# Attention pipeline of the AdaLN block: last query tile moved to other PSUM banks, and the transpose, rank and front work reordered on TensorE, ScalarE and VectorE

A Trainium2 kernel in raw Bass, reviewed for correctness before it was run.

## The reference

~~~python
import numpy as np
import jax
import jax.numpy as jnp
def _softmax(x, axis=-1):
    return jax.nn.softmax(x, axis=axis)
def _gelu(x):
    return jax.nn.gelu(x, approximate=True)
def _silu(x):
    return jax.nn.silu(x)
def _sigmoid(x):
    return jax.nn.sigmoid(x)
def _layernorm(x, axis=-1, eps=1e-05):
    m = jnp.mean(x, axis=axis, keepdims=True)
    v = jnp.var(x, axis=axis, keepdims=True)
    return (x - m) / jnp.sqrt(v + eps)
def _scatter_add(tgt, idx, src, axis=0):
    return tgt.at[idx].add(src)
def _segment_sum(src, seg, n):
    return jax.ops.segment_sum(src, seg, n)
kernel_name = 'mk_adaln_d1_jaxref_r4_8c4886'
def setup_inputs(seed: int=0):
    np.random.seed(seed)
    _w = jnp.asarray
    def _L0_attn_setup():
        import jax, jax.numpy as jnp
        import numpy as np
        B, S, D = (4, 512, 256)
        key = jax.random.key(seed)
        k1, k2 = jax.random.split(key)
        x = jax.random.normal(k1, (B, S, D), dtype=jnp.float32)
        W = jax.random.normal(k2, (2 * D, D), dtype=jnp.float32) * 0.02
        return {'x': x, 'W': W}
    _L0_attn_in = _L0_attn_setup()
    def _L0_ffn_setup():
        import jax, jax.numpy as jnp
        import numpy as np
        H = 256
        I = 128
        E = 32
        TOP_K = 6
        N_GROUP = 8
        TOPK_GROUP = 4
        SCALE = 2.5
        N_SHARED = 2
        SI = I * N_SHARED
        B, S = (2, 256)
        key = jax.random.key(seed)
        ks = jax.random.split(key, 8)
        x = jax.random.normal(ks[0], (B, S, H), jnp.float32)
        gate_weight = jax.random.normal(ks[1], (E, H), jnp.float32) * 0.02
        e_score_correction_bias = jax.random.normal(ks[2], (E,), jnp.float32) * 0.01
        experts_gate_up = jax.random.normal(ks[3], (E, 2 * I, H), jnp.float32) * 0.02
        experts_down = jax.random.normal(ks[4], (E, H, I), jnp.float32) * 0.02
        shared_gate_w = jax.random.normal(ks[5], (SI, H), jnp.float32) * 0.02
        shared_up_w = jax.random.normal(ks[6], (SI, H), jnp.float32) * 0.02
        shared_down_w = jax.random.normal(ks[7], (H, SI), jnp.float32) * 0.02
        return {'x': x, 'gate_weight': gate_weight, 'e_score_correction_bias': e_score_correction_bias, 'experts_gate_up': experts_gate_up, 'experts_down': experts_down, 'shared_gate_w': shared_gate_w, 'shared_up_w': shared_up_w, 'shared_down_w': shared_down_w}
    _L0_ffn_in = _L0_ffn_setup()
    _L0_c = _w((lambda *s: np.random.randn(*s).astype(np.float32) * 0.05)(8, 256))
    _L0_wmod = _w((lambda *s: np.random.randn(*s).astype(np.float32) * 0.05)(256, 6 * 256) * 256 ** (-0.5))
    _d = {'L0_attn_x': _L0_attn_in['x'], 'L0_attn_W': _L0_attn_in['W'], 'L0_ffn_gate_weight': _L0_ffn_in['gate_weight'], 'L0_ffn_e_score_correction_bias': _L0_ffn_in['e_score_correction_bias'], 'L0_ffn_experts_gate_up': _L0_ffn_in['experts_gate_up'], 'L0_ffn_experts_down': _L0_ffn_in['experts_down'], 'L0_ffn_shared_gate_w': _L0_ffn_in['shared_gate_w'], 'L0_ffn_shared_up_w': _L0_ffn_in['shared_up_w'], 'L0_ffn_shared_down_w': _L0_ffn_in['shared_down_w'], 'L0_c': _L0_c, 'L0_wmod': _L0_wmod}
    _x0 = _d['L0_attn_x']
    _d['L0_attn_x'] = jax.random.normal(jax.random.fold_in(jax.random.key(seed), 1), (8, 512, 256), dtype=_x0.dtype)
    del _x0
    return _d
def reference(L0_attn_x, L0_attn_W, L0_ffn_gate_weight, L0_ffn_e_score_correction_bias, L0_ffn_experts_gate_up, L0_ffn_experts_down, L0_ffn_shared_gate_w, L0_ffn_shared_up_w, L0_ffn_shared_down_w, L0_c, L0_wmod):
    def _L0_attn_ref(x, W):
        import jax, jax.numpy as jnp
        import numpy as np
        B, S, D = (4, 512, 256)
        d = x.shape[-1]
        kv = x @ W.T
        K, V = (kv[..., :d], kv[..., d:])
        n = x.shape[-2]
        causal = jnp.tril(jnp.ones((n, n), dtype=bool))
        mask = jnp.where(causal, jnp.float32(0.0), -jnp.inf).astype(x.dtype)
        scores = jnp.einsum('bqd,bkd->bqk', x, K) + mask
        attn = jax.nn.softmax(scores, axis=-1)
        return x + jnp.einsum('bqk,bkd->bqd', attn, V)
    def _L0_ffn_ref(x, gate_weight, e_score_correction_bias, experts_gate_up, experts_down, shared_gate_w, shared_up_w, shared_down_w):
        import jax, jax.numpy as jnp
        import numpy as np
        H = 256
        I = 128
        E = 32
        TOP_K = 6
        N_GROUP = 8
        TOPK_GROUP = 4
        SCALE = 2.5
        N_SHARED = 2
        SI = I * N_SHARED
        B, S = (2, 256)
        b, s, h = x.shape
        xf = x.reshape(-1, h)
        T = xf.shape[0]
        logits = xf.astype(jnp.float32) @ gate_weight.astype(jnp.float32).T
        scores = jax.nn.sigmoid(logits)
        sfc = scores + e_score_correction_bias[None, :]
        gs = E // N_GROUP
        group_scores = sfc.reshape(T, N_GROUP, gs).max(axis=-1)
        _, gidx = jax.lax.top_k(group_scores, TOPK_GROUP)
        gmask = jnp.zeros((T, N_GROUP), bool).at[jnp.arange(T)[:, None], gidx].set(True)
        smask = jnp.repeat(gmask, gs, axis=1)
        masked = jnp.where(smask, sfc, 0.0)
        _, topk_idx = jax.lax.top_k(masked, TOP_K)
        tw = jnp.take_along_axis(scores, topk_idx, axis=1)
        tw = tw / (tw.sum(-1, keepdims=True) + 1e-20)
        tw = (tw * SCALE).astype(xf.dtype)
        combine = jnp.zeros((T, E), xf.dtype).at[jnp.arange(T)[:, None], topk_idx].add(tw)
        def expert_step(acc, inp):
            gu, dn, c = inp
            g = xf @ gu[:I].T
            u = xf @ gu[I:].T
            o = jax.nn.silu(g) * u @ dn.T
            return (acc + c[:, None] * o, None)
        routed, _ = jax.lax.scan(expert_step, jnp.zeros_like(xf), (experts_gate_up, experts_down, combine.T))
        sh = jax.nn.silu(xf @ shared_gate_w.T) * (xf @ shared_up_w.T)
        shared_out = sh @ shared_down_w.T
        return (routed + shared_out).reshape(b, s, h)
    x = L0_attn_x
    mod = (_silu(L0_c) @ L0_wmod).reshape(L0_c.shape[0], 6, 1, -1)
    sa, ca, ga, sb, cb, gb = (mod[:, 0], mod[:, 1], mod[:, 2], mod[:, 3], mod[:, 4], mod[:, 5])
    ga = (2 * (ga >= 0) - 1) * jnp.maximum(jnp.abs(ga), 0.25)
    gb = (2 * (gb >= 0) - 1) * jnp.maximum(jnp.abs(gb), 0.25)
    h = _layernorm(x, axis=-1) * (1 + ca) + sa
    x = x + ga * _L0_attn_ref(h, L0_attn_W)
    h = _layernorm(x, axis=-1) * (1 + cb) + sb
    x = x + gb * _L0_ffn_ref(h, L0_ffn_gate_weight, L0_ffn_e_score_correction_bias, L0_ffn_experts_gate_up, L0_ffn_experts_down, L0_ffn_shared_gate_w, L0_ffn_shared_up_w, L0_ffn_shared_down_w)
    return x
_drawn_inputs = setup_inputs
def setup_inputs(seed=0):
    import zlib
    import numpy as np
    out = dict(_drawn_inputs(seed))
    spreads = {}
    factors = {'L0_ffn_gate_weight': 8.0,
     'L0_ffn_e_score_correction_bias': 8.0,
     'L0_ffn_experts_gate_up': 8.0,
     'L0_ffn_experts_down': 8.0,
     'L0_ffn_shared_gate_w': 8.0,
     'L0_ffn_shared_up_w': 8.0,
     'L0_ffn_shared_down_w': 8.0}
    for name, (base, spread) in spreads.items():
        noise = np.random.default_rng([zlib.crc32(name.encode()), seed]).standard_normal(out[name].shape)
        drawn = base * np.exp(spread * noise) if base else spread * noise
        out[name] = jnp.asarray(drawn.astype(out[name].dtype))
    for name, factor in factors.items():
        out[name] = (out[name] * factor).astype(out[name].dtype)
    return out
~~~

## The kernel before

This version passed the check below.

Parts that the change does not touch are left out, as marked.

~~~python
from contextlib import ExitStack
import concourse.bass as bass
from concourse import mybir
P = 128
ALU = mybir.AluOpType
ACT = mybir.ActivationFunctionType
AX = mybir.AxisListType
F32 = mybir.dt.float32
BF16 = mybir.dt.bfloat16
I32 = mybir.dt.int32
U32 = mybir.dt.uint32
LN_EPS = 1e-5
MIN_GATE = 0.25
MASKED = -1e30
N_GROUP, TOPK_GROUP, TOP_K, ROUTE_SCALE = 8, 4, 6, 2.5
SA, CA, GA, SB, CB, GB = range(6)
RSQRT_SEED = 0x5F3759DF
NEWTON = 3
XG = 8
YT = 8
def build_adaln_block(nc, x, wT, gateT, bias, guT, dnT, sguT, sdnT, cT, wmod, out):
    B, S, D = x.shape
    E = gateT.shape[1]
    I = dnT.shape[1]
    SI = sdnT.shape[0]
    KD = D // P
    KI = SI // P
    NT = S // P
    T = B * S
    NM = 6 * D
    EG = E // N_GROUP
    CAP = T + P
    ROWS = E * CAP + P
    ROW = D + 3 * TOP_K
    BLOCKS = T * TOP_K // P + E
    NH = -(-BLOCKS // P)
    with ExitStack() as ctx:
        def sb(name, shape, dt=F32):
            return ctx.enter_context(nc.sbuf_tensor(name, shape, dt))
        def sem(name):
            return ctx.enter_context(nc.semaphore(name))
# ... lines 42 to 44 left out
        sgu_s = sb("sgu_s", [P, KD, 2 * SI])
        sdn_s = sb("sdn_s", [P, KI, D])
        gb_all = sb("gb_all", [P, B, D])
        ident = sb("ident", [P, P])
# ... lines 49 to 61 left out
        def early(free, parts=P):
            view = dn_s[:].rearrange("p e d -> p (e d)")[0:parts, taken[0]:taken[0] + free]
            taken[0] += free
            return view
        wT_s = early(KD * 2 * D).rearrange("p (k n) -> p k n", k=KD)
        mod = early(NM, B)
        sign = early(2 * D, B).rearrange("p (j d) -> p j d", j=2)
        u = [early(D) for t in range(NT)]
        t1 = early(D)
        t2 = [early(D) for n in (0, 1)]
        probs = [early(S) for p in (0, 1)]
        pT_s = [early(NT * P) for p in (0, 1)]
        gateT_s = sb("gateT_s", [P, KD, E])
        bias_s = sb("bias_s", [P, 1, E])
# ... lines 76 to 87 left out
        KT = sb("KT", [P, KD, S])
        V = sb("V", [P, NT, D])
        h2T = sb("h2T", [P, KD, S])
        negmax = sb("negmax", [P, NT])
        rowsum = sb("rowsum", [P, NT])
        rinv = sb("rinv", [P, NT])
        th = sb("th", [P, S])
        sh = sb("sh", [P, KI, S])
        esig = sb("esig", [P, NT, E])
        scores = sb("scores", [P, NT, E])
# ... lines 98 to 143 left out
        mod_dram = nc.dram_tensor("mod_dram", [B, NM], F32)
        sorted_dram = nc.dram_tensor("sorted_dram", [ROWS, ROW], F32)
        y_dram = nc.dram_tensor("y_dram", [T * TOP_K, D], F32)
        expert_dram = nc.dram_tensor("expert_dram", [NH * P], I32)
        start_dram = nc.dram_tensor("start_dram", [NH * P], I32)
        expert_f_dram = nc.dram_tensor("expert_f_dram", [NH * P], F32)
        bank = [ctx.enter_context(nc.psum_tensor(f"bank{i}", [P, 512], F32)) for i in range(8)]
# ... lines 151 to 184 left out
        probs_turned = sem("probs_turned")
        pT_ready = sem("pT_ready")
        attended = sem("attended")
        o_scaled = sem("o_scaled")
        x2_ready = sem("x2_ready")
        h2_ready = sem("h2_ready")
# ... lines 191 to 197 left out
        rank_read = sem("rank_read")
        pos_ready = sem("pos_ready")
        scattered = [sem("scattered0"), sem("scattered1")]
        share_mm = sem("share_mm")
        tanh_ready = sem("tanh_ready")
        share_hidden = sem("share_hidden")
        share_down = sem("share_down")
        share_added = sem("share_added")
        table_steps = sem("table_steps")
        blocks_ready = sem("blocks_ready")
        blocks_turned = sem("blocks_turned")
        blocksT_ready = sem("blocksT_ready")
        cum_mm = sem("cum_mm")
        table_ready = sem("table_ready")
        table_stored = sem("table_stored")
        table_loaded = sem("table_loaded")
        base_ready = sem("base_ready")
        padded = sem("padded")
        xg_loaded = [sem(f"xg_loaded{n}") for n in range(XG)]
        xg_turned = sem("xg_turned")
        xgT_ready = sem("xgT_ready")
        gu_mm = sem("gu_mm")
        silu_ready = sem("silu_ready")
        hs_ready = sem("hs_ready")
        hs_turned = sem("hs_turned")
        hsT_ready = sem("hsT_ready")
        y_mm = sem("y_mm")
        dest_steps = sem("dest_steps")
        dest_ready = sem("dest_ready")
        y_ready = sem("y_ready")
        y_scattered = [sem(f"y_scattered{n}") for n in range(XG)]
        y_loaded = [sem(f"y_loaded{k}") for k in range(YT)]
        halved = sem("halved")
        added = sem("added")
        summed = sem("summed")
        gated = sem("gated")
        out_ready = sem("out_ready")
        out_stored = sem("out_stored")
        waits_apart = sem("waits_apart")
        def apart(eng):
            eng.sem_inc(waits_apart, 1)
        def run_batches(eng, front, attention):
            front(0, 0, 0)
            attention(0, 0, 0, False, True)
            with eng.Fori(0, B // 2 - 2) as m:
                attention(2 * m + 1, m, 1, True, True)
                attention(2 * m + 2, m + 1, 0, True, True)
            for b in range(B - 3, B):
                attention(b, b // 2, b % 2, True, b < B - 1)
        def first_slot(b):
            return 0 if isinstance(b, int) and b == 0 else NT
        def chain(eng, steps, base):
            done = [0]
            def link(ins):
                done[0] += 1
                ins.then_inc(steps, 1)
                eng.wait_ge(steps, base + done[0])
            link.done = done
            return link
        def run_blocks(eng, stages, skew, begin_turn=None):
            deep = max(skew)
            def one(r, q, k):
                for stage, s in zip(stages, skew):
                    if isinstance(r, int) and not 0 <= r - s < BLOCKS:
                        continue
                    stage(r - s, q + (k - s) // XG, (k - s) % XG, k - s)
            begin_turn = begin_turn or (lambda q: None)
            begin_turn(0)
            for r in range(XG):
                one(r, 0, r)
            with eng.Fori(1, BLOCKS // XG) as q:
                begin_turn(q)
                for k in range(XG):
                    one(XG * q + k, q, k)
            if deep:
                begin_turn(BLOCKS // XG)
            for r in range(BLOCKS, BLOCKS + deep):
                one(r, BLOCKS // XG, r - BLOCKS)
        def tile_of(buf, b, i):
            return buf[:, bass.ds(NT * b + i, 1), :].rearrange("p a d -> p (a d)")
        yt_place = gu_s[:].rearrange("p k e n -> p (k e n)")
        yt = [yt_place[:, TOP_K * D * k:TOP_K * D * (k + 1)] for k in range(YT)]
        y3 = [t[:, 0:3 * D] for t in yt]
        y1 = [t[:, 3 * D:4 * D] for t in yt]
        yg = [t[:, 4 * D:5 * D] for t in yt]
        def run_tiles(eng, stages):
            with eng.Fori(0, B * NT // YT) as m:
                for k in range(YT + len(stages) - 1):
                    for s, stage in enumerate(stages):
                        if 0 <= k - s < YT:
                            stage(YT * m + k - s, m, k - s)
        def load_outputs(eng, n, k):
            src = y_dram[bass.ds(n * (P * TOP_K), P * TOP_K), :].rearrange("(p j) d -> p (j d)", j=TOP_K)
            eng.dma_start(yt[k], src).then_inc(y_loaded[k], 16)
        def store_tile(eng, n):
            eng.dma_start(out.rearrange("b s d -> (b s) d")[bass.ds(n * P, P), :], tile_of(xs, 0, n)
                          ).then_inc(out_stored, 16)
        def write_pads(eng, engine, half):
            eng.wait_ge(base_ready, 1)
# ... lines 297 to 366 left out
        def _(pool):
# ... lines 368 to 393 left out
            g.tensor_copy(ident_bf[:], ident[:]).then_inc(consts_ready, 1)
            def front(b, m, p):
                for t in range(NT):
                    pool.wait_ge(front_normal, NT * b + t + 1)
                    apart(pool)
                    g.tensor_tensor(h[p][:, t, :], u[t], bc[p][:, SA, :], ALU.add).then_inc(h_ready, 1)
            def scatter(b, p):
                pool.wait_ge(pos_ready, b + 1)
                apart(pool)
                for t in range(NT):
                    for j in range(TOP_K):
                        g.indirect_dma_start(
                            out=sorted_dram[:, :], out_offset=bass.IndirectOffsetOnAxis(
                                ap=pos[p][:, t, j:j + 1].bitcast(U32), axis=0),
                            in_=rows[p][:, t, :], in_offset=None).then_inc(scattered[p], 16)
            def attention(b, m, p, late, more):
                if more:
                    front(b + 1, None, 1 - p)
                if not (isinstance(b, int) and b < 2):
                    pool.wait_ge(scattered[p], 16 * NT * TOP_K * m)
# ... lines 414 to 418 left out
                if late:
                    scatter(b - 1, 1 - p)
            run_batches(pool, front, attention)
            scatter(B - 1, (B - 1) % 2)
            def scatter_outputs(i, q, n, at):
# ... lines 424 to 445 left out
            run_tiles(pool, [third, gate, add_x])
        @block.tensor
        def _(pe):
            mm = nc.tensor.matmul
            pe.wait_ge(silu_c_steps, 3)
            for c in range(NM // 512):
                for k in range(KD):
                    last = mm(bank[c][0:B, :], silu_c[:, k, :], wmod_s[:, k, 512 * c:512 * (c + 1)],
                              start=(k == 0), stop=(k == KD - 1))
            last.then_inc(mod_mm, 1)
            pe.wait_ge(consts_ready, 1)
            def front(b, m, p):
                pe.wait_ge(h_ready, NT * b + NT)
                if not (isinstance(b, int) and b < 2):
                    pe.wait_ge(share_added, b - 1)
                for k in range(KD):
                    for t in range(NT):
                        last = nc.tensor.transpose(bank[k][:, P * t:P * (t + 1)], h[p][:, t, P * k:P * (k + 1)],
                                                   ident[:])
                    last.then_inc(h_turned, 1)
                pe.wait_ge(hT_ready, KD * b + KD)
                if not (isinstance(b, int) and b < 2):
                    pe.wait_ge(rank_read, b - 1)
                for c in range(KD):
                    for k in range(KD):
                        last = mm(bank[2 + c][:], wT_s[:, k, P * c:P * (c + 1)], hT[:, k, :],
                                  start=(k == 0), stop=(k == KD - 1))
                    last.then_inc(kt_mm, 1)
                for t in range(NT):
                    if t % 2 == 0:
                        pe.wait_ge(KT_ready, KD * b + t // 2 + 1)
                    for k in range(KD):
                        last = mm(bank[2 + t // 2][:, D * (t % 2):D * (t % 2 + 1)], hT[:, k, P * t:P * (t + 1)],
                                  wT_s[:, k, D:2 * D], start=(k == 0), stop=(k == KD - 1))
                    if t % 2 == 1:
                        last.then_inc(v_mm, 1)
            def share(b, c):
                if c == 0:
                    pe.wait_ge(V_ready, 2 * (b + 1) + 2 if not (isinstance(b, int) and b == B - 1) else 2 * B)
                else:
                    pe.wait_ge(share_hidden, KI * b + c)
                for n in range(2):
                    for k in range(KD):
                        last = mm(bank[2 + n][:], sgu_s[:, k, SI * n + P * c:SI * n + P * (c + 1)], h2T[:, k, :],
                                  start=(k == 0), stop=(k == KD - 1))
                last.then_inc(share_mm, 1)
            def share_out(b):
                pe.wait_ge(share_hidden, KI * b + KI)
                for t in range(NT):
                    for c in range(KI):
                        last = mm(bank[t // 2][:, D * (t % 2):D * (t % 2 + 1)], sh[:, c, P * t:P * (t + 1)],
                                  sdn_s[:, c, :], start=(c == 0), stop=(c == KI - 1))
                last.then_inc(share_down, 1)
            def rank_of(b):
                pe.wait_ge(sel_ready, b + 1)
                flat = sel[:].rearrange("p t e -> p (t e)")
                mm(bank[2][:, 0:NT * E], earlier[:], flat, start=True, stop=False, skip_group_check=True)
                for t in range(1, NT):
                    mm(bank[2][:, E * t:E * NT], ones_bf[:], flat[:, 0:E * (NT - t)], start=False, stop=(t == NT - 1),
                       skip_group_check=True)
                for t in range(NT):
                    last = mm(bank[3][:, 0:E], ones_bf[:], sel[:, t, :], start=(t == 0), stop=(t == NT - 1))
                last.then_inc(rank_mm, 1)
            def score(b, i):
                keys = P * (i + 1)
                for k in range(KD):
                    mm(bank[4 + i % 2][:, 0:keys], hT[:, k, P * i:P * (i + 1)], KT[:, k, 0:keys],
                       start=(k == 0), stop=False)
                mm(bank[4 + i % 2][:, P * i:keys], ident_bf[:], causal[:], start=False, stop=True
                   ).then_inc(scored, 1)
            def attention(b, m, p, late, more):
                def turn(i):
                    pe.wait_ge(probs_ready, NT * b + i + 1)
                    for j in range(i + 1):
                        last = nc.tensor.transpose(bank[6][:, P * j:P * (j + 1)], probs[i % 2][:, P * j:P * (j + 1)],
                                                   ident[:])
                    last.then_inc(probs_turned, 1)
                def attend(i):
                    pe.wait_ge(pT_ready, NT * b + i + 1)
                    if i == 0:
                        pe.wait_ge(V_ready, 2 * b + 2)
                    else:
                        pe.wait_ge(o_scaled, NT * b + i)
                    for j in range(i + 1):
                        last = mm(bank[7][:, 0:D], pT_s[i % 2][:, P * j:P * (j + 1)], V[:, j, :], start=(j == 0),
                                  stop=(j == i))
                    last.then_inc(attended, 1)
                if not late:
                    score(b, 0)
                    score(b, 1)
                if late:
                    if isinstance(b, int) and b == 1 or not isinstance(b, int) or b:
                        pe.wait_ge(experts_loaded, 16 * (2 + KD))
                    share(b - 1, 0)
                turn(0)
                score(b, 2)
                attend(0)
                if late:
                    share(b - 1, 1)
                turn(1)
                score(b, 3)
                attend(1)
                if late:
                    share_out(b - 1)
                    rank_of(b - 1)
                turn(2)
                attend(2)
                turn(3)
                attend(3)
                if more:
                    front(b + 1, None, 1 - p)
                    score(b + 1, 0)
                    score(b + 1, 1)
                pe.wait_ge(h2_ready, NT * b + NT)
                if late and not more:
                    pe.wait_ge(share_added, b)
                for k in range(KD):
                    for t in range(NT):
                        last = nc.tensor.transpose(bank[k][:, P * t:P * (t + 1)], rows[p][:, t, P * k:P * (k + 1)],
                                                   ident[:])
                    last.then_inc(h2_turned, 1)
                pe.wait_ge(h2T_ready, KD * b + KD)
                for t in range(NT):
                    for k in range(KD):
                        last = mm(bank[7][:, E * t:E * (t + 1)], h2T[:, k, P * t:P * (t + 1)], gateT_s[:, k, :],
                                  start=(k == 0), stop=(k == KD - 1))
                last.then_inc(logits_mm, 1)
            run_batches(pe, front, attention)
            pe.wait_ge(rank_read, B - 1)
            share(B - 1, 0)
            share(B - 1, 1)
            share_out(B - 1)
            rank_of(B - 1)
            pe.wait_ge(blocks_ready, 1)
            nc.tensor.transpose(bank[4][0:E, 0:P], blocks_f[:], ident[:]).then_inc(blocks_turned, 1)
            pe.wait_ge(blocksT_ready, 1)
            mm(bank[5][:, 0:E], blocksT[:], upto[:], start=True, stop=True).then_inc(cum_mm, 1)
            pe.wait_ge(share_added, B)
            pe.wait_ge(table_ready, 1)
            pe.wait_ge(table_loaded, 16 * 3)
            pe.wait_ge(down_loaded, 16)
            expert_reg = [pe.alloc_register(f"expert{n}") for n in range(XG)]
            def load_expert(i, q, n, at):
                pe.reg_load(expert_reg[n], expert_row[0:1, bass.ds(i, 1)])
            def turn_rows(i, q, n, at):
                pe.wait_ge(xg_loaded[n], 16 * (q + 1))
                for k in range(KD):
                    last = nc.tensor.transpose(bank[n % 2][:, P * k:P * (k + 1)], xg[n][:, P * k:P * (k + 1)],
                                               ident[:])
                last.then_inc(xg_turned, 1)
            def up(i, q, n, at):
                e = pe.snap(expert_reg[n], min_val=0, max_val=E - 1)
                pe.wait_ge(xgT_ready, i + 1)
                for k in range(KD):
                    last = mm(bank[2 + n % 2][:, 0:2 * I], xgT[n % 2][:, P * k:P * (k + 1)],
                              gu_s[:, k, bass.ds(e, 1), :].rearrange("p a n -> p (a n)"), start=(k == 0),
                              stop=(k == KD - 1))
                last.then_inc(gu_mm, 1)
            def turn_hidden(i, q, n, at):
                pe.wait_ge(hs_ready, i + 1)
                nc.tensor.transpose(bank[4 + n % 2][:, 0:P], hs[n % 2], ident[:]).then_inc(hs_turned, 1)
            def down(i, q, n, at):
                e = pe.snap(expert_reg[n], min_val=0, max_val=E - 1)
                pe.wait_ge(hsT_ready, i + 1)
                if not (isinstance(i, int) and i < 2):
                    pe.wait_ge(y_ready, i - 1)
                mm(bank[6 + n % 2][:, 0:D], hsT[n % 2], dn_s[:, bass.ds(e, 1), :].rearrange("p a n -> p (a n)"),
                   start=True, stop=True).then_inc(y_mm, 1)
            run_blocks(pe, [turn_rows, up, load_expert, turn_hidden, down], [0, 1, 0, 2, 3])
        @block.scalar
        def _(act):
            a = nc.scalar.activation
            copy = nc.scalar.copy
            act.wait_ge(w_loaded, 16 * 5)
            a(sig_c[:], cT_s[:], ACT.Exp, scale=-1.0).then_inc(exp_c_ready, 1)
            def normal(b, slot, scaled, ready):
                for t in range(NT):
                    act.wait_ge(scaled, NT * b + t + 1)
                    a(u[t], u[t], ACT.Copy, scale=rs_y[:, slot + t:slot + t + 1]).then_inc(ready, 1)
            def front(b, m, p):
                for k in range(KD):
                    act.wait_ge(h_turned, KD * b + k + 1)
                    copy(hT[:, k, :], bank[k][:]).then_inc(hT_ready, 1)
                for c in range(KD):
                    act.wait_ge(kt_mm, KD * b + c + 1)
                    copy(KT[:, c, :], bank[2 + c][:]).then_inc(KT_ready, 1)
                for c in range(2):
                    act.wait_ge(v_mm, 2 * b + c + 1)
                    copy(V[:, 2 * c:2 * c + 2, :].rearrange("p a d -> p (a d)"), bank[2 + c][:]).then_inc(V_ready, 1)
            def share(b, c):
                act.wait_ge(share_mm, KI * b + c + 1)
                a(th[:], bank[2][:], ACT.Tanh, scale=0.5).then_inc(tanh_ready, 1)
            def attention(b, m, p, late, more):
                def exps(i):
                    keys = P * (i + 1)
                    act.wait_ge(max_ready, NT * b + i + 1)
                    if i >= 2:
                        act.wait_ge(probs_turned, NT * b + i - 1)
                    a(probs[i % 2][:, 0:keys], bank[4 + i % 2][:, 0:keys], ACT.Exp, bias=negmax[:, i:i + 1],
                      accum_out=rowsum[:, i:i + 1]).then_inc(probs_ready, 1)
                def copy_turned(i):
                    act.wait_ge(probs_turned, NT * b + i + 1)
                    if i >= 2:
                        act.wait_ge(attended, NT * b + i - 1)
                    copy(pT_s[i % 2][:, 0:P * (i + 1)], bank[6][:, 0:P * (i + 1)]).then_inc(pT_ready, 1)
                exps(0)
                exps(1)
                if late:
                    share(b - 1, 0)
                copy_turned(0)
                exps(2)
                if late:
                    share(b - 1, 1)
                copy_turned(1)
                exps(3)
                copy_turned(2)
                if more:
                    normal(b + 1, NT, front_scaled, front_normal)
                copy_turned(3)
                if more:
                    front(b + 1, None, 1 - p)
                normal(b, 0, norm2_scaled, norm2_normal)
                for k in range(KD):
                    act.wait_ge(h2_turned, KD * b + k + 1)
                    copy(h2T[:, k, :], bank[k][:]).then_inc(h2T_ready, 1)
                act.wait_ge(logits_mm, b + 1)
                a(esig[:].rearrange("p t e -> p (t e)"), bank[7][:, 0:NT * E], ACT.Exp, scale=-1.0
                  ).then_inc(esig_ready, 1)
            normal(0, 0, front_scaled, front_normal)
            run_batches(act, front, attention)
            share(B - 1, 0)
            share(B - 1, 1)
            act.dma_start(sorted_dram[E * CAP:E * CAP + P, :], pad[:]).then_inc(padded, 16)
            act.wait_ge(table_ready, 1)
            for dst, src in ((expert_dram, table_e), (start_dram, table_r), (expert_f_dram, table_f)):
                for n in range(NH):
                    act.dma_start(dst[P * n:P * (n + 1)].rearrange("(p a) -> p a", a=1), src[:, n:n + 1]
                                  ).then_inc(table_stored, 16)
            act.wait_ge(table_stored, 16 * 3 * NH)
            act.dma_start(start_row, start_dram[:].rearrange("(a n) -> a n", a=1)).then_inc(table_loaded, 16)
            act.dma_start(expert_row, expert_dram[:].rearrange("(a n) -> a n", a=1)).then_inc(table_loaded, 16)
            act.dma_start(expert_bc, expert_f_dram[:].partition_broadcast(P)).then_inc(table_loaded, 16)
            write_pads(act, mybir.EngineType.Activation, 1)
            def copy_rows(i, q, n, at):
                act.wait_ge(xg_turned, i + 1)
                if not (isinstance(i, int) and i < 2):
                    act.wait_ge(gu_mm, i - 1)
                copy(xgT[n % 2], bank[n % 2][:, 0:D]).then_inc(xgT_ready, 1)
            def silu(i, q, n, at):
                act.wait_ge(gu_mm, i + 1)
                if not (isinstance(i, int) and i < 2):
                    act.wait_ge(hs_ready, i - 1)
                a(sg[n % 2], bank[2 + n % 2][:, 0:I], ACT.Silu).then_inc(silu_ready, 1)
            def copy_hidden(i, q, n, at):
                act.wait_ge(hs_turned, i + 1)
                if not (isinstance(i, int) and i < 2):
                    act.wait_ge(y_mm, i - 1)
                copy(hsT[n % 2], bank[4 + n % 2][:, 0:P]).then_inc(hsT_ready, 1)
            run_blocks(act, [copy_rows, silu, copy_hidden], [0, 1, 2])
            def store(n, m, k):
                act.wait_ge(out_ready, n + 1)
                apart(act)
                store_tile(act, n)
            run_tiles(act, [store])
        @block.vector
        def _(dve):
            v = nc.vector
            dve.wait_ge(exp_c_ready, 1)
# ... lines 714 to 741 left out
            STAT_STEPS = 5 + 3 * NEWTON
# ... lines 743 to 764 left out
            def scale_tiles(b, slot, scale, scaled):
                for t in range(NT):
                    v.scalar_tensor_tensor(out=u[t], in0=tile_of(xs, b, t), scalar=mv[:, slot + t, 0:1], in1=scale,
                                           op0=ALU.subtract, op1=ALU.mult).then_inc(scaled, 1)
            def front(b, m, p):
                dve.wait_ge(bc_loaded[p], 16 * (m + 1))
                apart(dve)
# ... lines 772 to 776 left out
            CHOOSE = 13
            def choose_groups(b):
# ... lines 779 to 801 left out
                link(last)
                return link
            def choose_experts(b, p, link):
                apart(dve)
# ... lines 806 to 825 left out
            PLACE = 6
# ... lines 827 to 831 left out
                dve.wait_ge(rank_steps, b + 1)
                v.tensor_tensor(base[:], base[:], bank[3][:, 0:E], ALU.add).then_inc(rank_read, 1)
            def place(b, p):
                link = chain(dve, place_steps, PLACE * b)
                def of_each(table, out):
                    for t in range(NT):
                        last = v.tensor_tensor(pr[:, t], eq[:, t], table[:, t, :].rearrange("p (a e) -> p a e", a=1)
                                               .to_broadcast([P, TOP_K, E]), ALU.mult)
                    link(last)
                    with nc.allow_low_precision(reason="whole numbers, at most one of them not 0"):
                        return v.tensor_reduce(out, pr[:], AX.X, ALU.add)
                link(of_each(scores, raw[:]))
                link(v.tensor_reduce(tsum[:], raw[:], AX.X, ALU.add))
                link(v.tensor_scalar(tsum[:], tsum[:], 1e-20, None, ALU.add))
                link(v.reciprocal(tsum[:], tsum[:]))
                for t in range(NT):
                    v.tensor_scalar(rows[p][:, t, D + 2 * TOP_K:ROW], raw[:, t, :], tsum[:, t:t + 1], ROUTE_SCALE,
                                    ALU.mult, ALU.mult)
                v.tensor_scalar(dest0[:], dest0[:], float(S * TOP_K), None, ALU.add)
                of_each(sfc, pos[p][:]).then_inc(pos_ready, 1)
                assert link.done[0] == PLACE, link.done
            def share(b, c):
                dve.wait_ge(tanh_ready, KI * b + c + 1)
                v.scalar_tensor_tensor(out=th[:], in0=th[:], scalar=1.0, in1=bank[2][:], op0=ALU.add, op1=ALU.mult
                                       ).then_inc(share_steps, 1)
                dve.wait_ge(share_steps, (KI + 1) * b + c + 1)
                v.scalar_tensor_tensor(out=sh[:, c, :], in0=th[:], scalar=0.5, in1=bank[3][:], op0=ALU.mult,
                                       op1=ALU.mult).then_inc(share_hidden, 1)
            def add_share(b):
                dve.wait_ge(share_down, b + 1)
                gb = tile_of(gb_all, 0, b).rearrange("p (a d) -> p a d", a=1).to_broadcast([P, 2, D])
                halves = [sh[:, c, :].rearrange("p (a d) -> p a d", a=2) for c in range(NT // 2)]
                for c in range(NT // 2):
                    last = v.tensor_tensor(halves[c], bank[c][:].rearrange("p (a d) -> p a d", a=2), gb, ALU.mult)
                last.then_inc(share_steps, 1)
                dve.wait_ge(share_steps, (KI + 1) * (b + 1))
                for c in range(NT // 2):
                    two = xs[:, bass.ds(NT * b + 2 * c, 2), :]
                    last = v.tensor_tensor(two, two, halves[c], ALU.add)
                last.then_inc(share_added, 1)
            def attention(b, m, p, late, more):
                def row_max(b, i):
                    dve.wait_ge(scored, NT * b + i + 1)
                    v.tensor_reduce(negmax[:, i:i + 1], bank[4 + i % 2][:, 0:P * (i + 1)], AX.X, ALU.max, negate=True
                                    ).then_inc(max_ready, 1)
                steps = chain(dve, attend_steps, 2 * NT * b)
                def output(i):
                    dve.wait_ge(attended, NT * b + i + 1)
                    steps(v.reciprocal(rinv[:, i:i + 1], rowsum[:, i:i + 1]))
                    v.scalar_tensor_tensor(out=t1, in0=bank[7][:, 0:D], scalar=rinv[:, i:i + 1], in1=h[p][:, i, :],
                                           op0=ALU.mult, op1=ALU.add).then_inc(o_scaled, 1)
                    dve.wait_ge(o_scaled, NT * b + i + 1)
                    steps(v.tensor_tensor(t2[i % 2], t1, bc[p][:, GA, :], ALU.mult))
                    v.tensor_tensor(tile_of(xs, b, i), tile_of(xs, b, i), t2[i % 2], ALU.add).then_inc(x2_ready, 1)
                if late:
                    link = choose_groups(b - 1)
                    share(b - 1, 0)
                    choose_experts(b - 1, 1 - p, link)
                else:
                    row_max(b, 0)
                    row_max(b, 1)
                row_max(b, 2)
                output(0)
                if late:
                    share(b - 1, 1)
                row_max(b, 3)
                output(1)
                if late:
                    read_ranks(b - 1)
                if more:
                    front(b + 1, m + 1 if p == 1 else m, 1 - p)
                output(2)
                if late:
                    add_share(b - 1)
                output(3)
                dve.wait_ge(x2_ready, NT * b + NT)
                apart(dve)
                dve.wait_ge(h_ready, NT * (b + 2) if more else NT * B)
                apart(dve)
                if isinstance(b, int) and b == 0:
                    for q in (0, 1):
                        dve.wait_ge(x_loaded[q], 16 * (B // 2))
                        apart(dve)
                statistics(b + 1, [b] if isinstance(b, int) and b >= B - 2 else [b, b + 2])
                scale_tiles(b, 0, bc[p][:, CB, :], norm2_scaled)
                if more:
                    row_max(b + 1, 0)
                    row_max(b + 1, 1)
                if late:
                    place(b - 1, 1 - p)
            for q in (0, 1):
                dve.wait_ge(x_loaded[q], 16)
                apart(dve)
            statistics(0, [0, 1])
            dve.wait_ge(gb_loaded, 16)
            run_batches(dve, front, attention)
            link = choose_groups(B - 1)
            share(B - 1, 0)
            choose_experts(B - 1, (B - 1) % 2, link)
            share(B - 1, 1)
            read_ranks(B - 1)
            place(B - 1, (B - 1) % 2)
            link = chain(dve, table_steps, 0)
            dve.wait_ge(rank_read, B)
            v.tensor_copy(base_i[:], base[:]).then_inc(base_ready, 1)
            link(v.tensor_tensor(cum[:], base[:], area[:], ALU.subtract))
            link(v.tensor_scalar(blocks_i[:], cum[:], float(P - 1), None, ALU.add))
            link(v.tensor_scalar(blocks_i[:], blocks_i[:], P.bit_length() - 1, None, ALU.logical_shift_right))
            v.tensor_copy(blocks_f[:], blocks_i[:]).then_inc(blocks_ready, 1)
            dve.wait_ge(blocks_turned, 1)
            v.tensor_copy(blocksT[:], bank[4][0:E, 0:P]).then_inc(blocksT_ready, 1)
            dve.wait_ge(cum_mm, 1)
            link(v.tensor_copy(cum[:], bank[5][:, 0:E]))
            link(v.tensor_tensor(cum_ex[:], cum[:], blocks_f[:], ALU.subtract))
            for n in range(NH):
                link(v.tensor_scalar(hit[:], cum[:], block_no[:, n:n + 1], None, ALU.is_le))
                link(v.tensor_reduce(e_f[:, n:n + 1], hit[:], AX.X, ALU.add))
                link(v.scalar_tensor_tensor(out=hit[:], in0=experts_iota[:], scalar=e_f[:, n:n + 1], in1=cum_ex[:],
                                            op0=ALU.is_equal, op1=ALU.mult))
                link(v.tensor_reduce(skipped[:, n:n + 1], hit[:], AX.X, ALU.add))
# ... lines 952 to 991 left out
def kernel(**inputs):
# ... lines 993 to 1007 left out
    args = [nc.dram_tensor(k, a.shape, mb.dt.from_np(a.dtype), kind="ExternalInput").ap() for k, a in arrays.items()]
    out = nc.dram_tensor("out", f["L0_attn_x"].shape, mb.dt.float32, kind="ExternalOutput").ap()
    build_adaln_block(nc, *args, out)
    r = run(nc, [arrays], core_ids=[0])
    return r.results[0]["out"]
~~~

## The change

The change shortens the serial tail of each batch's attention. The last query tile transposes its probabilities into bank 4 and accumulates its output in bank 5, both idle by then, so it no longer queues behind tile 2 on banks 6 and 7. TensorE therefore runs `turn(3)` before `attend(2)`, and ScalarE copies the last transpose before normalising the next batch. VectorE starts the next batch's front work before reading the ranks, and the rank matmuls run ahead of the shared expert's down projection.

~~~diff
--- before.py
+++ after.py
@@ -243,8 +243,12 @@
                 attention(2 * m + 1, m, 1, True, True)
                 attention(2 * m + 2, m + 1, 0, True, True)
             for b in range(B - 3, B):
                 attention(b, b // 2, b % 2, True, b < B - 1)
+        def attended_in(i):
+            return bank[7 if i < NT - 1 else 5]
+        def turned_in(i):
+            return bank[6 if i < NT - 1 else 4]
         def first_slot(b):
             return 0 if isinstance(b, int) and b == 0 else NT
         def chain(eng, steps, base):
             done = [0]
@@ -496,8 +500,9 @@
                         last = mm(bank[t // 2][:, D * (t % 2):D * (t % 2 + 1)], sh[:, c, P * t:P * (t + 1)],
                                   sdn_s[:, c, :], start=(c == 0), stop=(c == KI - 1))
                 last.then_inc(share_down, 1)
             def rank_of(b):
+                pe.wait_ge(share_hidden, KI * b + KI)
                 pe.wait_ge(sel_ready, b + 1)
                 flat = sel[:].rearrange("p t e -> p (t e)")
                 mm(bank[2][:, 0:NT * E], earlier[:], flat, start=True, stop=False, skip_group_check=True)
                 for t in range(1, NT):
@@ -516,19 +521,19 @@
             def attention(b, m, p, late, more):
                 def turn(i):
                     pe.wait_ge(probs_ready, NT * b + i + 1)
                     for j in range(i + 1):
-                        last = nc.tensor.transpose(bank[6][:, P * j:P * (j + 1)], probs[i % 2][:, P * j:P * (j + 1)],
+                        last = nc.tensor.transpose(turned_in(i)[:, P * j:P * (j + 1)], probs[i % 2][:, P * j:P * (j + 1)],
                                                    ident[:])
                     last.then_inc(probs_turned, 1)
                 def attend(i):
                     pe.wait_ge(pT_ready, NT * b + i + 1)
                     if i == 0:
                         pe.wait_ge(V_ready, 2 * b + 2)
-                    else:
+                    elif i < NT - 1:
                         pe.wait_ge(o_scaled, NT * b + i)
                     for j in range(i + 1):
-                        last = mm(bank[7][:, 0:D], pT_s[i % 2][:, P * j:P * (j + 1)], V[:, j, :], start=(j == 0),
+                        last = mm(attended_in(i)[:, 0:D], pT_s[i % 2][:, P * j:P * (j + 1)], V[:, j, :], start=(j == 0),
                                   stop=(j == i))
                     last.then_inc(attended, 1)
                 if not late:
                     score(b, 0)
@@ -545,17 +550,18 @@
                 turn(1)
                 score(b, 3)
                 attend(1)
                 if late:
+                    rank_of(b - 1)
                     share_out(b - 1)
-                    rank_of(b - 1)
                 turn(2)
+                turn(3)
                 attend(2)
-                turn(3)
                 attend(3)
                 if more:
                     front(b + 1, None, 1 - p)
                     score(b + 1, 0)
+                    pe.wait_ge(o_scaled, NT * (b + 1))
                     score(b + 1, 1)
                 pe.wait_ge(h2_ready, NT * b + NT)
                 if late and not more:
                     pe.wait_ge(share_added, b)
@@ -646,9 +652,9 @@
                 def copy_turned(i):
                     act.wait_ge(probs_turned, NT * b + i + 1)
                     if i >= 2:
                         act.wait_ge(attended, NT * b + i - 1)
-                    copy(pT_s[i % 2][:, 0:P * (i + 1)], bank[6][:, 0:P * (i + 1)]).then_inc(pT_ready, 1)
+                    copy(pT_s[i % 2][:, 0:P * (i + 1)], turned_in(i)[:, 0:P * (i + 1)]).then_inc(pT_ready, 1)
                 exps(0)
                 exps(1)
                 if late:
                     share(b - 1, 0)
@@ -658,11 +664,11 @@
                     share(b - 1, 1)
                 copy_turned(1)
                 exps(3)
                 copy_turned(2)
+                copy_turned(3)
                 if more:
                     normal(b + 1, NT, front_scaled, front_normal)
-                copy_turned(3)
                 if more:
                     front(b + 1, None, 1 - p)
                 normal(b, 0, norm2_scaled, norm2_normal)
                 for k in range(KD):
@@ -877,9 +883,9 @@
                 steps = chain(dve, attend_steps, 2 * NT * b)
                 def output(i):
                     dve.wait_ge(attended, NT * b + i + 1)
                     steps(v.reciprocal(rinv[:, i:i + 1], rowsum[:, i:i + 1]))
-                    v.scalar_tensor_tensor(out=t1, in0=bank[7][:, 0:D], scalar=rinv[:, i:i + 1], in1=h[p][:, i, :],
+                    v.scalar_tensor_tensor(out=t1, in0=attended_in(i)[:, 0:D], scalar=rinv[:, i:i + 1], in1=h[p][:, i, :],
                                            op0=ALU.mult, op1=ALU.add).then_inc(o_scaled, 1)
                     dve.wait_ge(o_scaled, NT * b + i + 1)
                     steps(v.tensor_tensor(t2[i % 2], t1, bc[p][:, GA, :], ALU.mult))
                     v.tensor_tensor(tile_of(xs, b, i), tile_of(xs, b, i), t2[i % 2], ALU.add).then_inc(x2_ready, 1)
@@ -895,12 +901,12 @@
                 if late:
                     share(b - 1, 1)
                 row_max(b, 3)
                 output(1)
+                if more:
+                    front(b + 1, m + 1 if p == 1 else m, 1 - p)
                 if late:
                     read_ranks(b - 1)
-                if more:
-                    front(b + 1, m + 1 if p == 1 else m, 1 - p)
                 output(2)
                 if late:
                     add_share(b - 1)
                 output(3)
~~~

## The check

The check is the build for the chip, then a run in the instruction-level simulator with its race detector on. The run must end, and the outputs must be finite and agree with the reference within bounds. The ways it can end:

A. it passes
B. a data race: two accesses to the same memory (SBUF, PSUM or DRAM) that nothing orders, a PSUM bank conflict among them
C. a semaphore race: a wait that different increments can meet, or an increment or clear that is not ordered with a wait and can change what the wait sees
D. deadlock or hang: instructions wait on each other for ever, whether the build finds the cycle, the simulator stops, or the run times out
E. NaN or inf turns up in an output or on the way
F. wrong values: finite, but they differ from the reference by more than the check allows
G. a read of memory that was never written or still holds another tile's data, or an access out of bounds
H. the build refuses the kernel: no space, an operand or instruction that the hardware rules do not allow, or a check of the builder such as low-precision accumulation
I. the chip stops the program with an error

## The review, before the run

Sizes used: NT = 4, KD = 2, KI = 2, B = 8.

**Bank 4 (new: transposes of tile 3).**
- `turn(3)` overwrites `score(b, 2)`, which `row_max(b, 2)` and `exps(2)` read. `turn(2)` has already waited `probs_ready` 4b+3, and `exps(2)` itself waited for the maximum, so both reads are over.
- `copy_turned(3)` then reads the bank. The next writer is `score(b + 1, 0)`, after `attend(3)` has waited `pT_ready` 4b+4. Closed.

**Bank 5 (new: output of tile 3).**
- `attend(3)` overwrites `score(b, 3)`. `turn(3)` waited `probs_ready` 4b+4, which follows `row_max(b, 3)` and `exps(3)`. Closed.
- `output(3)` reads it on VectorE and increments `o_scaled` from the same instruction. The next writer, `score(b + 1, 1)`, follows the new `pe.wait_ge(o_scaled, NT * (b + 1))`. This wait deserves the closest look; its count is exactly four per batch.
- At b = 7 there is no next score. The next writer is the `cum_mm` matmul, behind `blocksT_ready`, later in VectorE's own order.

**Banks 6 and 7.**
- Bank 6: `turn(0)` of the next batch follows `attend(2)`'s wait on `pT_ready` 4b+3.
- Bank 7: `attend(1)` and `attend(2)` keep their `o_scaled` waits. The logits overwrite it after `h2_ready`, which follows all of `x2_ready` for the batch. `attend(3)` no longer touches it, so dropping its wait is right.

**Banks 0 to 3.**
- `rank_of` used to inherit `share_out`'s wait. Moved ahead, it has its own `share_hidden` KI·b+KI, so VectorE has finished banks 2 and 3.
- `read_ranks` is ordered before the next KT matmuls by `rank_read`. `front(b + 1)` waits for value b, which `read_ranks(b - 1)` supplies.
- `share_out` uses banks 0 and 1; `share_added` guards their reuse.

**SBUF reuse.**
- `pT_s[1]` is rewritten by `copy_turned(3)` after `attended` 4b+2, and `pT_s[0]` by `copy_turned(2)` after 4b+1.
- `probs[1]` is rewritten in batch b+1 after ScalarE waited `probs_turned` 4b+4.
- `u` is rewritten by VectorE's earlier `front`. The Pool reads of `u` for batch b−1 precede `h2_ready`, the TensorE logits and `esig`. VectorE needs `esig` for `choose_groups(b - 1)`, which still comes before `front`. The lost wait in `read_ranks` is therefore not needed for this. `choose_groups`'s own wait lies in omitted lines.
- `sh`: `add_share` waits `share_down`, so moving `share_out` later is harmless.

**Deadlock.**
- `turn(3)` needs `exps(3)`, which needs `row_max(b, 3)` and `turn(1)`. `row_max(b, 3)` precedes `output(1)` on VectorE and needs only `score(b, 3)`.
- `copy_turned(3)` needs `turn(3)` and `attend(1)`, both ahead of `attend(2)` on TensorE.
- `rank_of` needs `sel` and the second shared hidden half, both produced before `row_max(b, 3)`.
- `output(3)` needs `attend(3)` and, through `add_share`, `share_out`. Both precede the new `o_scaled` wait, and nothing VectorE does before `output(3)` depends on `score(b + 1, ·)`. No cycle.
- VectorE's `front(b + 1)` does not depend on the ranks in visible code.

**Edges.** b = 0 takes the path without late work, where `front` already followed `output(1)` directly. The Fori covers batches 1 to 4 and plain Python covers 5 to 7; only b = 7 has `more` false. The final share and rank calls keep their order and gain one already satisfied wait.

**Semaphores.** Each changed counter has one incrementing engine, in order. Two increments may now run ahead of one wait, as `scored` already did.

**Shapes and numerics.** The fourth transpose fills 512 fp32 columns, exactly one bank. Output uses 256. Every producer and consumer goes through `turned_in` or `attended_in`, so the banks agree. Each new accumulation opens with `start`, and the arithmetic is unchanged.

Least trusted place: the bank 5 handover between `output(3)` and `score(b + 1, 1)`, followed by the omitted bodies of VectorE's `front` and `read_ranks`.

Chances: A 0.88, B 0.05, C 0.01, D 0.03, E 0.005, F 0.01, G 0.005, H 0.005, I 0.005.

Forecast: A

## The result

The version passed the check.

## An earlier try

An earlier version of this change failed with a data race:

~~~text
PsumBankConflict: PSUM bank conflict (core 0): PE WRITE(bank7) and the earlier DVE READ(bank7) both use PSUM bank 7, partitions 0-31, and nothing orders them: the earlier instruction is DVE instruction #53 and engine PE is only synchronized with DVE instructions through #51. Two engines may not access one 2048-byte PSUM bank within the same 32-partition quadrant at the same time, reads included and whether or not their bytes overlap (here partitions 0-127 on DVE and 0-127 on PE): the bank is one single-ported RAM per partition and the hardware does not arbitrate. On trn2 the NEFF runs to completion and NRT reports TRAINIUM_NC_ERROR_TYPE_PSUM_COLLISION (NRT_EXEC_COMPLETED_WITH_ERR, code 1004), a colliding read can return corrupted data and a colliding Activation or DVE write is mostly dropped; measured for every pairing of a PE write, an Activation read or write and a DVE read or write in one block, clean across quadrants and across banks. Order the two with a semaphore wait, or put them on different banks. (neuron-cc's scheduler fences such pairs, in a pass concourse does not run; Tile serializes the accesses to each PSUM bank.)
[cut]
~~~

From that version to this one:

~~~diff
--- before.py
+++ after.py
@@ -238,18 +238,20 @@
             eng.sem_inc(waits_apart, 1)
         def run_batches(eng, front, attention):
             front(0, 0, 0)
             attention(0, 0, 0, False, True)
             with eng.Fori(0, B // 2 - 2) as m:
                 attention(2 * m + 1, m, 1, True, True)
                 attention(2 * m + 2, m + 1, 0, True, True)
             for b in range(B - 3, B):
                 attention(b, b // 2, b % 2, True, b < B - 1)
+        def attended_in(i):
+            return bank[7 if i < NT - 1 else 5]
         def turned_in(i):
             return bank[6 if i < NT - 1 else 4]
         def first_slot(b):
             return 0 if isinstance(b, int) and b == 0 else NT
         def chain(eng, steps, base):
             done = [0]
             def link(ins):
                 done[0] += 1
                 ins.then_inc(steps, 1)
@@ -521,22 +523,22 @@
                     pe.wait_ge(probs_ready, NT * b + i + 1)
                     for j in range(i + 1):
                         last = nc.tensor.transpose(turned_in(i)[:, P * j:P * (j + 1)], probs[i % 2][:, P * j:P * (j + 1)],
                                                    ident[:])
                     last.then_inc(probs_turned, 1)
                 def attend(i):
                     pe.wait_ge(pT_ready, NT * b + i + 1)
                     if i == 0:
                         pe.wait_ge(V_ready, 2 * b + 2)
-                    elif i >= 2:
-                        pe.wait_ge(o_scaled, NT * b + i - 1)
+                    elif i < NT - 1:
+                        pe.wait_ge(o_scaled, NT * b + i)
                     for j in range(i + 1):
-                        last = mm(bank[7][:, D * (i % 2):D * (i % 2 + 1)], pT_s[i % 2][:, P * j:P * (j + 1)], V[:, j, :], start=(j == 0),
+                        last = mm(attended_in(i)[:, 0:D], pT_s[i % 2][:, P * j:P * (j + 1)], V[:, j, :], start=(j == 0),
                                   stop=(j == i))
                     last.then_inc(attended, 1)
                 if not late:
                     score(b, 0)
                     score(b, 1)
                 if late:
                     if isinstance(b, int) and b == 1 or not isinstance(b, int) or b:
                         pe.wait_ge(experts_loaded, 16 * (2 + KD))
                     share(b - 1, 0)
@@ -552,18 +554,19 @@
                     rank_of(b - 1)
                     share_out(b - 1)
                 turn(2)
                 turn(3)
                 attend(2)
                 attend(3)
                 if more:
                     front(b + 1, None, 1 - p)
                     score(b + 1, 0)
+                    pe.wait_ge(o_scaled, NT * (b + 1))
                     score(b + 1, 1)
                 pe.wait_ge(h2_ready, NT * b + NT)
                 if late and not more:
                     pe.wait_ge(share_added, b)
                 for k in range(KD):
                     for t in range(NT):
                         last = nc.tensor.transpose(bank[k][:, P * t:P * (t + 1)], rows[p][:, t, P * k:P * (k + 1)],
                                                    ident[:])
                     last.then_inc(h2_turned, 1)
@@ -875,19 +878,19 @@
             def attention(b, m, p, late, more):
                 def row_max(b, i):
                     dve.wait_ge(scored, NT * b + i + 1)
                     v.tensor_reduce(negmax[:, i:i + 1], bank[4 + i % 2][:, 0:P * (i + 1)], AX.X, ALU.max, negate=True
                                     ).then_inc(max_ready, 1)
                 steps = chain(dve, attend_steps, 2 * NT * b)
                 def output(i):
                     dve.wait_ge(attended, NT * b + i + 1)
                     steps(v.reciprocal(rinv[:, i:i + 1], rowsum[:, i:i + 1]))
-                    v.scalar_tensor_tensor(out=t1, in0=bank[7][:, D * (i % 2):D * (i % 2 + 1)], scalar=rinv[:, i:i + 1], in1=h[p][:, i, :],
+                    v.scalar_tensor_tensor(out=t1, in0=attended_in(i)[:, 0:D], scalar=rinv[:, i:i + 1], in1=h[p][:, i, :],
                                            op0=ALU.mult, op1=ALU.add).then_inc(o_scaled, 1)
                     dve.wait_ge(o_scaled, NT * b + i + 1)
                     steps(v.tensor_tensor(t2[i % 2], t1, bc[p][:, GA, :], ALU.mult))
                     v.tensor_tensor(tile_of(xs, b, i), tile_of(xs, b, i), t2[i % 2], ALU.add).then_inc(x2_ready, 1)
                 if late:
                     link = choose_groups(b - 1)
                     share(b - 1, 0)
                     choose_experts(b - 1, 1 - p, link)
                 else:
~~~

## Which parts matter

Each of these was run through the same check:

- the change without its part at lines 500 to 520 (from `pe.wait_ge(sel_ready, b + 1)`) of the kernel before: read memory that it had not written, or went out of bounds ("RuntimeError: Attempt to read data for psum tensor bank4 (id: 5) accessed memory that's partially uninitialized")
- the change without its part at lines 527 to 553 (from `else:`) of the kernel before: gave wrong values ("output 0 (8, 512, 256): relative error 4.558e-01 (under 2e-2 is asked for); farthest at (0, 456, 137): 15.143156051635742 for -5.789881706237793")
- the change without its part at lines 650 to 664 (from `copy(pT_s[i % 2][:, 0:P * (i + 1)], bank[6][:, 0:P * (i + 1)]).then_in`) of the kernel before: read memory that it had not written, or went out of bounds ("RuntimeError: Attempt to read data for psum tensor bank6 (id: 7) accessed memory that's partially uninitialized")

## Why

The check passed, race detector included. Tile 3 gets banks whose old contents are already spent, each later reuse has a wait, and producers and consumers name the same bank. NT is 4.

**Bank 4, transposes of tile 3.** The bank holds `score(b, 2)`, read by `row_max(b, 2)` and `exps(2)`. `turn(2)` comes before `turn(3)` on TensorE and waits `probs_ready` 4b+3, an increment made by `exps(2)` itself. After `copy_turned(3)` the next writer, in every batch but the last, is `score(b + 1, 0)`, behind `attend(3)`, which waits `pT_ready` 4b+4. This bank is also why `turn(3)` may precede `attend(2)`. On bank 6 it relied on `attend(2)` waiting for ScalarE's copy of tile 2.

Two runs show that both ends must move together. With the transposes still in bank 6, the copy read a partly uninitialised bank 4. Scores had filled only columns 0 to 383 there, and the copy reads 512. With the copy still on bank 6, the same fault came up on bank 6.

**Bank 5, output of tile 3.** `score(b, 3)` is finished with once `turn(3)` has waited `probs_ready` 4b+4, so `attend(3)` needs no `o_scaled` wait before it writes. With the TensorE part at lines 527 to 553 left out, VectorE read bank 5 while the product went to bank 7. The scores there are finite, so the run ended with relative error 4.558e-01. The farthest element is row 456, which lies in tile 3 (rows 384 to 511).

In every batch but the last, the next writer is `score(b + 1, 1)`, behind `pe.wait_ge(o_scaled, NT * (b + 1))`. No earlier wait covers `output(3)`. In `front(b + 1)` the latest VectorE work that TensorE waits for is `add_share` (in batch 0, which has none, VectorE's own `front`), which precedes `output(3)`. Dropping the wait, or lowering it by one, would leave the read of `output(3)` unordered with that write (not run).

**Bank 7.** `attend(1)` and `attend(2)` wait `o_scaled` 4b+1 and 4b+2, so each write follows the previous tile's read. The earlier try put alternate tiles in the two halves of bank 7 and relaxed these waits. `attend(1)` then had none, and `attend(2)` waited only for `output(0)`. The detector reported a PE write against a DVE read of bank 7, since columns do not separate two accesses to one bank. The message does not say which tile's write it hit; `attend(3)` too waited for one output fewer, `output(1)`.

**Banks 2 and 3.** `rank_of` now runs before `share_out`, whose `share_hidden` wait used to cover it. Its own `pe.wait_ge(share_hidden, KI * b + KI)` restores that: VectorE increments `share_hidden` from the read of bank 3, after its read of bank 2. The run without lines 500 to 520 dropped this wait too, but the bank 4 message explains that failure, so the wait was not tested by itself.

**No cycle.** `turn(3)` needs `exps(3)`, hence `row_max(b, 3)`, which stands before `output(1)` and so before the `output(2)` that waits for `attend(2)`. On TensorE `score(b, 3)` precedes `turn(3)`. `copy_turned(3)` needs `turn(3)` and `attend(1)`, both earlier on TensorE than `attend(2)`. The new `o_scaled` wait needs `attend(3)` and `share_out`, both ahead of it.

**Not settled.** The `o_scaled` and `share_hidden` waits were not removed singly. Whether VectorE's `front` may safely precede `read_ranks` rests partly on bodies left out of the listing; the pass supports it, but no run isolates it. Nothing shows whether the new order is faster.

## On a chip

The simulator pass does not show that routing on a chip picks the same experts: the Trainium skill's page "ScalarE: Activation LUTs" measures `exp` off by up to 165 ULP, and a top-k choice near a tie could turn on that; how closely the simulator follows those tables rests on nothing shown. The speed gain on a chip likewise rests on nothing shown.

## The review in hindsight

The forecast of A was right. What decided it was following each bank to its next writer instead of stopping at the new write. The clearest case is bank 5: "The next writer, `score(b + 1, 1)`, follows the new `pe.wait_ge(o_scaled, NT * (b + 1))`", with the count checked as four per batch.

Two other steps fit the runs. "Every producer and consumer goes through `turned_in` or `attended_in`" names the property that the three partial versions broke. "`attend(1)` and `attend(2)` keep their `o_scaled` waits" names what the earlier try had weakened.

There is a small gap. For bank 4 the review names only `score(b + 1, 0)` as the next writer. The last batch has no such score; the writer there is the transpose of `blocks_f`. That is safe, because it too follows `attend(3)` on TensorE, but the review closed this edge only for bank 5.

## What to carry to other kernels

When a tile moves to another PSUM bank, check three things: the last reader of what the bank held, the same bank at writer and reader, and a wait from the new reader to the bank's next writer. A reader left on a bank with old finite data can give wrong numbers with no error, as one run here did. Splitting one bank by columns does not let two engines use it at once; the earlier try failed on this, and the Trainium skill's page "PSUM — Partial Sum Buffer" says disjoint columns of one bank and quadrant still collide.
